# Start-up rework of a fused attention and FFN kernel: weight pieces and DMA order, interleaving of the first two token groups, wide first units in spare PSUM banks, a free list for activation buffers

A Trainium2 kernel in raw Bass for eight cores, reviewed for correctness before it was run.

## The reference

~~~python
import numpy as np
import jax
import jax.numpy as jnp
def _softmax(x, axis=-1):
    return jax.nn.softmax(x, axis=axis)
def _gelu(x):
    return jax.nn.gelu(x, approximate=True)
def _silu(x):
    return jax.nn.silu(x)
def _sigmoid(x):
    return jax.nn.sigmoid(x)
def _layernorm(x, axis=-1, eps=1e-5):
    m = jnp.mean(x, axis=axis, keepdims=True)
    v = jnp.var(x, axis=axis, keepdims=True)
    return (x - m) / jnp.sqrt(v + eps)
def _scatter_add(tgt, idx, src, axis=0):
    return tgt.at[idx].add(src)
def _segment_sum(src, seg, n):
    return jax.ops.segment_sum(src, seg, n)
kernel_name = 'mk_prb_d1_jaxref_1024_3d6b6d'
def setup_inputs(seed: int = 0):
    np.random.seed(seed)
    _w = jnp.asarray
    def _L0_attn_setup():
        import jax, jax.numpy as jnp
        import numpy as np
        D_K = 128
        key = jax.random.key(seed)
        ks = jax.random.split(key, 5)
        B, T, D = (4, 2048, 1024)
        scale = 0.02
        return {'x': jax.random.normal(ks[0], (B, T, D), dtype=jnp.float32), 'Wq': jax.random.normal(ks[1], (D, D_K), dtype=jnp.float32) * scale, 'Wk': jax.random.normal(ks[2], (D, D_K), dtype=jnp.float32) * scale, 'Wv': jax.random.normal(ks[3], (D, D_K), dtype=jnp.float32) * scale, 'Wo': jax.random.normal(ks[4], (D_K, D), dtype=jnp.float32) * scale}
    _L0_attn_in = _L0_attn_setup()
    def _L0_ffn_setup():
        import jax, jax.numpy as jnp
        import numpy as np
        B, S, D_MODEL, D_FF = (4, 2048, 1024, 4096)
        def _quantum_transform(hidden, theta, w_real, w_imag):
            imag = w_imag * jnp.sin(theta + hidden * 0.1)
            quantum_phase = jnp.cos(theta) * w_real + jnp.sin(theta) * w_imag
            return hidden + quantum_phase * imag * 0.1
        key = jax.random.key(seed)
        ks = jax.random.split(key, 8)
        return {'x': jax.random.normal(ks[0], (B, S, D_MODEL), dtype=jnp.float32), 'W1': jax.random.normal(ks[1], (D_MODEL, D_FF), dtype=jnp.float32) * (1.0 / np.sqrt(D_MODEL)), 'b1': jnp.zeros((D_FF,), dtype=jnp.float32), 'quantum_phases': jax.random.normal(ks[2], (D_FF,), dtype=jnp.float32) * (2.0 * np.pi), 'quantum_weights_real': jax.random.normal(ks[3], (D_FF,), dtype=jnp.float32) * 0.1, 'quantum_weights_imag': jax.random.normal(ks[4], (D_FF,), dtype=jnp.float32) * 0.1, 'W2': jax.random.normal(ks[5], (D_FF, D_MODEL), dtype=jnp.float32) * (1.0 / np.sqrt(D_FF)), 'b2': jnp.zeros((D_MODEL,), dtype=jnp.float32)}
    _L0_ffn_in = _L0_ffn_setup()
    _d = {
        "L0_attn_x": _L0_attn_in["x"],
        "L0_attn_Wq": _L0_attn_in["Wq"],
        "L0_attn_Wk": _L0_attn_in["Wk"],
        "L0_attn_Wv": _L0_attn_in["Wv"],
        "L0_attn_Wo": _L0_attn_in["Wo"],
        "L0_ffn_W1": _L0_ffn_in["W1"],
        "L0_ffn_b1": _L0_ffn_in["b1"],
        "L0_ffn_quantum_phases": _L0_ffn_in["quantum_phases"],
        "L0_ffn_quantum_weights_real": _L0_ffn_in["quantum_weights_real"],
        "L0_ffn_quantum_weights_imag": _L0_ffn_in["quantum_weights_imag"],
        "L0_ffn_W2": _L0_ffn_in["W2"],
        "L0_ffn_b2": _L0_ffn_in["b2"],
    }
    _x0 = _d["L0_attn_x"]
    _d["L0_attn_x"] = jax.random.normal(jax.random.fold_in(jax.random.key(seed), 1), (16, 2048, 1024), dtype=_x0.dtype)
    del _x0
    return _d
def reference(L0_attn_x, L0_attn_Wq, L0_attn_Wk, L0_attn_Wv, L0_attn_Wo, L0_ffn_W1, L0_ffn_b1, L0_ffn_quantum_phases, L0_ffn_quantum_weights_real, L0_ffn_quantum_weights_imag, L0_ffn_W2, L0_ffn_b2):
    def _L0_attn_ref(x, Wq, Wk, Wv, Wo):
        import jax, jax.numpy as jnp
        import numpy as np
        D_K = 128
        Q = x @ Wq
        K = x @ Wk
        V = x @ Wv
        d_k = Q.shape[-1]
        logits = jnp.einsum('bqd,bkd->bqk', Q, K) * d_k ** (-0.5)
        T = logits.shape[-1]
        causal = jnp.triu(jnp.ones((T, T), dtype=bool), k=1)
        logits = jnp.where(causal, -jnp.inf, logits)
        attn = jax.nn.softmax(logits, axis=-1)
        out = jnp.einsum('bqk,bkd->bqd', attn, V)
        return out @ Wo
    def _L0_ffn_ref(x, W1, b1, quantum_phases, quantum_weights_real, quantum_weights_imag, W2, b2):
        import jax, jax.numpy as jnp
        import numpy as np
        B, S, D_MODEL, D_FF = (4, 2048, 1024, 4096)
        def _quantum_transform(hidden, theta, w_real, w_imag):
            imag = w_imag * jnp.sin(theta + hidden * 0.1)
            quantum_phase = jnp.cos(theta) * w_real + jnp.sin(theta) * w_imag
            return hidden + quantum_phase * imag * 0.1
        hidden = jnp.einsum('bsd,df->bsf', x, W1) + b1
        q = _quantum_transform(hidden, quantum_phases, quantum_weights_real, quantum_weights_imag)
        act = jax.nn.relu(q)
        return jnp.einsum('bsf,fd->bsd', act, W2) + b2
    x = L0_attn_x
    xn = _layernorm(x, axis=-1)
    x = x + _L0_attn_ref(xn, L0_attn_Wq, L0_attn_Wk, L0_attn_Wv, L0_attn_Wo) + _L0_ffn_ref(xn, L0_ffn_W1, L0_ffn_b1, L0_ffn_quantum_phases, L0_ffn_quantum_weights_real, L0_ffn_quantum_weights_imag, L0_ffn_W2, L0_ffn_b2)
    return x
~~~

## The kernel before

This version passed the check below.

~~~python
import math
import numpy as np
import ml_dtypes
from contextlib import ExitStack
import concourse.bass as bass
import concourse.mybir as mybir
from concourse.bass_utils import run_bass_kernel_spmd
F32 = mybir.dt.float32
BF16 = mybir.dt.bfloat16
AF = mybir.ActivationFunctionType
ALU = mybir.AluOpType
AX = mybir.AxisListType
NCORE = 8
T = 2048
D = 1024
DK = 128
DFF = 4096
NSEQ = 2
NTOK = NSEQ * T
NCD = D // 128
NCF = DFF // 128
GT = 256
NG = NTOK // GT
GPS = T // GT
QSCALE = float(DK) ** -0.5
LNEPS = 1e-5
LAG = 5
NRB = 12
XBAR = 4
WARM = 100
RELU_ACT = 8
PIECES = (1, 1, 1, 1, 2, 2, 2, 2, 4, 4, 4, 4, 4)
NPIECE = len(PIECES)
FIRST = [sum(PIECES[:p]) for p in range(NPIECE)]
PIECE_OF = [p for p in range(NPIECE) for _ in range(PIECES[p])]
MAGIC = 1.5 * 2.0 ** 23
PI_HI = 3.140625
PI_LO = math.pi - PI_HI
class Queue:
    def __init__(self, sem):
        self.sem = sem
        self.count = 0
        self.items = []
        self.passed = {}
    def after(self, *tokens):
        for tok in tokens:
            if tok is None:
                continue
            sem, value = tok
            if self.passed.get(sem.name, 0) >= value:
                continue
            self.passed[sem.name] = value
            self.items.append(lambda e, sem=sem, value=value: e.wait_ge(sem, value))
    def do(self, fn):
        self.items.append(fn)
    def mark(self, fn):
        self.count += 1
        self.items.append(lambda e: fn(e).then_inc(self.sem, 1))
        return (self.sem, self.count)
    def run(self, engine):
        for fn in self.items:
            fn(engine)
class Landing:
    def __init__(self, sem):
        self.sem = sem
        self.n = 0
    def start(self, queue, fn):
        self.n += 16
        queue.do(lambda e: fn(e).then_inc(self.sem, 16))
        return (self.sem, self.n)
def build_nc():
    nc = bass.Bass("TRN2", target_bir_lowering=False)
    def dram(name, shape, dt=F32, kind="ExternalInput"):
        return nc.dram_tensor(name, shape, dt, kind=kind).ap()
    x_in = dram("x", [NTOK, D])
    w1 = dram("w1", [D * DFF])
    w2 = dram("w2", [DFF * D])
    wqkv = dram("wqkv", [128, 3 * NCD * DK])
    wo = dram("wo", [DK, D])
    fpar = dram("fpar", [128, 4 * NCF + 8])
    b2rep = dram("b2rep", [128, D])
    maskd = dram("maskd", [128, 128], BF16)
    idn = dram("idn", [128, 128], BF16)
    out = dram("out", [NTOK, D], kind="ExternalOutput")
    with ExitStack() as ctx:
        def sbuf(name, shape, dt=F32):
            return ctx.enter_context(nc.sbuf_tensor(name, shape, dt))
        def psum(name, shape, dt=F32):
            return ctx.enter_context(nc.psum_tensor(name, shape, dt))
        def sem(name):
            return ctx.enter_context(nc.semaphore(name))
        W1_sb = sbuf("W1_sb", [128, NCD * DFF], BF16)
        W2_sb = sbuf("W2_sb", [128, NCF * D], BF16)
        Wqkv_sb = sbuf("Wqkv_sb", [128, 3 * NCD * DK], BF16)
        Wq_sb, Wk_sb, Wv_sb = (Wqkv_sb[:, i * NCD * DK:(i + 1) * NCD * DK]
                               for i in range(3))
        Wo_sb = sbuf("Wo_sb", [128, D], BF16)
        fp_sb = sbuf("fp_sb", [128, 4 * NCF + 8])
        fc_sb = fp_sb[:, 4 * NCF:4 * NCF + 8]
        Rp_sb = sbuf("Rp_sb", [128, NCF])
        ph_sb = sbuf("ph_sb", [128, NCF])
        idn_sb = sbuf("idn_sb", [128, 128], BF16)
        mask_sb = sbuf("mask_sb", [128, 128], BF16)
        X = [sbuf(f"X{i}", [128, D]) for i in range(5)]
        xn_tm = sbuf("xn_tm", [128, D], BF16)
        xn = [sbuf(f"xn{i}", [128, NCD * GT], BF16) for i in range(3)]
        Q_fm = sbuf("Q_fm", [128, GT], BF16)
        K_fm = sbuf("K_fm", [128, T], BF16)
        V_tm = sbuf("V_tm", [128, T], BF16)
        lg = sbuf("lg", [128, T])
        pr = sbuf("pr", [128, T], BF16)
        pT = sbuf("pT", [128, T], BF16)
        diag = sbuf("diag", [128, 128], BF16)
        o_fm = [sbuf(f"o_fm{i}", [128, GT], BF16) for i in range(2)]
        rb = [sbuf(f"rb{i}", [128, GT], BF16) for i in range(NRB)]
        ss = [sbuf(f"ss{i}", [128, GT], BF16) for i in range(2)]
        u2 = [sbuf(f"u2{i}", [128, GT]) for i in range(2)]
        bn = [sbuf(f"bn{i}", [128, 12]) for i in range(2)]
        mv = [sbuf(f"mv{i}", [128, 2]) for i in range(2)]
        rs = [sbuf(f"rs{i}", [128, 2]) for i in range(2)]
        mx = sbuf("mx", [128, 8])
        sm = [sbuf(f"sm{i}", [128, 2]) for i in range(2)]
        psO = [psum(f"psO{i}", [128, 512]) for i in range(4)]
        psW = [psum(f"psW{i}", [128, 512]) for i in range(2)]
        psA = [psum(f"psA{i}", [128, 512]) for i in range(2)]
        pe = Queue(sem("s_pe"))
        dve = Queue(sem("s_dve"))
        act = Queue(sem("s_act"))
        pool = Queue(sem("s_pool"))
        sp = Queue(sem("s_sp"))
        land = lambda name: Landing(sem(name))
        l_const = land("l_const")
        l_idn = land("l_idn")
        l_mask = land("l_mask")
        l_b2 = [land(f"l_b2_{i}") for i in range(5)]
        l_w1 = [land(f"l_w1_{i}") for i in range(NPIECE)]
        l_w2 = [land(f"l_w2_{i}") for i in range(NPIECE)]
        l_wqkv = land("l_wqkv")
        l_xt = land("l_xt")
        l_pt = land("l_pt")
        l_wo = land("l_wo")
        l_x = [land(f"l_x{i}") for i in range(5)]
        l_o = [[land(f"l_o{i}{h}") for h in range(2)] for i in range(5)]
        t_x = {}
        def load_x(tile, buf, *free):
            sp.after(*free)
            t_x[tile] = l_x[buf].start(sp, lambda e: e.dma_start(
                X[buf][:], x_in[tile * 128:(tile + 1) * 128, :]))
        t_const = l_const.start(act, lambda e: e.dma_start(fp_sb[:], fpar))
        t_idn = l_idn.start(act, lambda e: e.dma_start(idn_sb[:], idn))
        load_x(0, 0)
        load_x(1, 1)
        load_x(2, 2, t_x[1])
        load_x(3, 3)
        t_mask = l_mask.start(sp, lambda e: e.dma_start(mask_sb[:], maskd))
        t_w1, t_w2 = {}, {}
        def load_w1(p):
            cols = NCD * PIECES[p] * 128
            src = w1[FIRST[p] * 128 * D:FIRST[p] * 128 * D + 128 * cols].rearrange(
                "(p c) -> p c", p=128)
            dst = W1_sb[:, FIRST[p] * D:FIRST[p] * D + cols]
            t_w1[p] = l_w1[p].start(pool, lambda e: e.dma_start(dst, src))
        def load_w2(p):
            cols = PIECES[p] * D
            src = w2[FIRST[p] * 128 * D:FIRST[p] * 128 * D + 128 * cols].rearrange(
                "(p c) -> p c", p=128)
            dst = W2_sb[:, FIRST[p] * D:FIRST[p] * D + cols]
            t_w2[p] = l_w2[p].start(pool, lambda e: e.dma_start(dst, src))
        def w1_block(c, k):
            p = PIECE_OF[c]
            at = FIRST[p] * D + (k * PIECES[p] + c - FIRST[p]) * 128
            return W1_sb[:, at:at + 128]
        pool.after(t_x[0])
        load_w1(0)
        load_w1(1)
        t_ones = dve.mark(lambda e: e.memset(diag[:], 1.0))
        pe.after(t_ones)
        def idle_work(n):
            for _ in range(n):
                pe.do(lambda e: e.matmul(psW[1][:, 0:128], diag[:], diag[:], start=True,
                                         stop=True, skip_group_check=True))
        idle_work(WARM)
        b1c = fp_sb[:, 0:NCF]
        thc = fp_sb[:, NCF:2 * NCF]
        wrc = fp_sb[:, 2 * NCF:3 * NCF]
        wic = fp_sb[:, 3 * NCF:4 * NCF]
        tmp = [lg[:, i * NCF:(i + 1) * NCF] for i in range(6)]
        act.do(lambda e: e.preload_act_table_set("trig_and_small"))
        def angles():
            dve.after(t_const)
            k0 = dve.mark(lambda e: e.tensor_scalar(
                tmp[0], thc, 1.0 / math.pi, MAGIC, ALU.mult, ALU.add))
            dve.after(k0)
            k1 = dve.mark(lambda e: e.tensor_scalar(
                tmp[0], tmp[0], MAGIC, None, ALU.subtract))
            dve.after(k1)
            k2 = dve.mark(lambda e: e.scalar_tensor_tensor(
                tmp[1], tmp[0], -PI_HI, thc, ALU.mult, ALU.add))
            dve.after(k2)
            k3 = dve.mark(lambda e: e.scalar_tensor_tensor(
                tmp[1], tmp[0], -PI_LO, tmp[1], ALU.mult, ALU.add))
            act.after(k3)
            act.do(lambda e: e.activation(tmp[2], tmp[1], AF.Sin))
            t_sc = act.mark(lambda e: e.activation(
                tmp[3], tmp[1], AF.Sin, bias=fc_sb[:, 0:1]))
            return t_sc
        def phases(t_sc):
            dve.after(t_sc)
            k4 = dve.mark(lambda e: e.tensor_tensor(tmp[4], tmp[3], wrc, ALU.mult))
            k5 = dve.mark(lambda e: e.tensor_tensor(tmp[5], tmp[2], wic, ALU.mult))
            dve.after(k5)
            k6 = dve.mark(lambda e: e.tensor_tensor(tmp[4], tmp[4], tmp[5], ALU.add))
            dve.after(k6)
            t_rp = dve.mark(lambda e: e.scalar_tensor_tensor(
                Rp_sb[:], tmp[4], 0.1, wic, ALU.mult, ALU.mult))
            t_ph = dve.mark(lambda e: e.scalar_tensor_tensor(
                ph_sb[:], b1c, 0.1, tmp[1], ALU.mult, ALU.add))
            return t_rp, t_ph
        bank_no = [0]
        bank_free = [None, None]
        def take_bank():
            b = bank_no[0] % 2
            bank_no[0] += 1
            return b, bank_free[b]
        t_xn = {}
        xn_buf = [g % 3 for g in range(NG)]
        t_tm_free = {}
        f1_done = {}
        ln_ix = [0]
        def ln_stats(tile, buf):
            i = ln_ix[0] % 2
            ln_ix[0] += 1
            dve.after(t_x[tile])
            dve.do(lambda e: e.bn_stats(bn[i][:, 0:6], X[buf][:, 0:512]))
            t = dve.mark(lambda e: e.bn_stats(bn[i][:, 6:12], X[buf][:, 512:1024]))
            dve.after(t)
            t = dve.mark(lambda e: e.bn_aggr(mv[i][:], bn[i][:]))
            pool.after(t)
            t = pool.mark(lambda e: e.tensor_scalar(
                rs[i][:, 0:1], mv[i][:, 1:2], LNEPS, None, ALU.add))
            pool.after(t, t_const)
            t = pool.mark(lambda e: e.tensor_tensor(
                rs[i][:, 1:2], rs[i][:, 0:1], fc_sb[:, 1:2], ALU.pow))
            return i, t
        def ln_norm(buf, st, tm, tm_key):
            i, t = st
            dve.after(t, t_tm_free.get(tm_key))
            return dve.mark(lambda e: e.tensor_scalar(
                tm, X[buf][:], mv[i][:, 0:1], rs[i][:, 1:2],
                ALU.subtract, ALU.mult))
        def ln_transpose(tile, tm, tm_key, t_norm, copier):
            g, tt = divmod(tile, 2)
            b, free = take_bank()
            ps = psA[b][:].bitcast(BF16)
            pe.after(t_norm, t_idn, free)
            for k in range(NCD):
                fn = lambda e, k=k: e.transpose(
                    ps[:, k * 128:(k + 1) * 128], tm[:, k * 128:(k + 1) * 128],
                    idn_sb[:])
                if k < NCD - 1:
                    pe.do(fn)
            t = pe.mark(fn)
            t_tm_free[tm_key] = t
            copier.after(t, f1_done[g - 3] if g >= 3 else None)
            dst = xn[xn_buf[g]][:].rearrange("p (k n) -> p k n", k=NCD)[
                :, :, tt * 128:(tt + 1) * 128]
            src = ps.rearrange("p (k n) -> p k n", k=NCD)
            t_xn[g, tt] = bank_free[b] = copier.mark(
                (lambda e: e.copy(dst, src)) if copier is act else
                (lambda e: e.tensor_copy(dst, src)))
        def ln_move(tile, t_norm):
            g, tt = divmod(tile, 2)
            dst = xn[xn_buf[g]][:].rearrange("p (k n) -> p k n", k=NCD)[
                :, :, tt * 128:(tt + 1) * 128]
            sp.after(t_norm, f1_done[g - 3] if g >= 3 else None)
            t_xn[g, tt] = t_tm_free["tm"] = l_xt.start(
                sp, lambda e: e.dma_start_transpose(dst, xn_tm[:]))
        t_q, t_k, t_v = {}, {}, {}
        def qk(g):
            b, free = take_bank()
            xg = xn[xn_buf[g]]
            pe.after(t_xn[g, 0], t_xn[g, 1], *wqkv_token, free)
            for col, w in ((0, Wq_sb), (GT, Wk_sb)):
                for k in range(NCD):
                    fn = lambda e, k=k, col=col, w=w: e.matmul(
                        psA[b][:, col:col + GT], w[:, k * DK:(k + 1) * DK],
                        xg[:, k * GT:(k + 1) * GT], start=(k == 0),
                        stop=(k == NCD - 1), skip_group_check=True)
                    if col == 0 or k < NCD - 1:
                        pe.do(fn)
            t = pe.mark(fn)
            pos = (g % GPS) * GT
            act.after(t)
            t_q[g] = act.mark(lambda e: e.activation(
                Q_fm[:], psA[b][:, 0:GT], AF.Copy, scale=QSCALE))
            t_k[g] = bank_free[b] = act.mark(lambda e: e.copy(
                K_fm[:, pos:pos + GT], psA[b][:, GT:2 * GT]))
        def vv(g):
            b, free = take_bank()
            xg = xn[xn_buf[g]]
            pe.after(*wqkv_token, free)
            for tt in range(2):
                for k in range(NCD):
                    fn = lambda e, k=k, tt=tt: e.matmul(
                        psA[b][:, tt * 128:(tt + 1) * 128],
                        xg[:, k * GT + tt * 128:k * GT + (tt + 1) * 128],
                        Wv_sb[:, k * DK:(k + 1) * DK], start=(k == 0),
                        stop=(k == NCD - 1), skip_group_check=True)
                    if tt == 0 or k < NCD - 1:
                        pe.do(fn)
            t = pe.mark(fn)
            pos = (g % GPS) * GT
            act.after(t)
            t_v[g] = bank_free[b] = act.mark(lambda e: e.copy(
                V_tm[:, pos:pos + GT], psA[b][:, 0:GT]))
        state = {"exp": None, "pt": None, "pv": None}
        t_max, t_exp, t_diag, t_pt, t_o = {}, {}, {}, {}, {}
        wo_done = {}
        seg_w = lambda J, si: min((J % 16 + 1) * 128 - si * 512, 512)
        n_seg = lambda J: (J % 16) // 4 + 1
        def logits(J, si):
            g, half = divmod(J, 2)
            w = seg_w(J, si)
            last = si == n_seg(J) - 1
            b, free = take_bank()
            pe.after(t_q[g], t_k[g], t_mask, t_idn, free)
            fn = lambda e: e.matmul(
                psA[b][:, 0:w], Q_fm[:, half * 128:(half + 1) * 128],
                K_fm[:, si * 512:si * 512 + w], start=True, stop=not last,
                skip_group_check=True)
            if last:
                pe.do(fn)
                fn = lambda e: e.matmul(
                    psA[b][:, w - 128:w], idn_sb[:], mask_sb[:], start=False,
                    stop=True, skip_group_check=True)
            t = pe.mark(fn)
            dve.after(t, state["exp"])
            t = dve.mark(lambda e: e.tensor_scalar(
                lg[:, si * 512:si * 512 + w], psA[b][:, 0:w], 1.0, None,
                ALU.mult, ALU.max, accum_out=mx[:, si:si + 1]))
            bank_free[b] = t
            if last:
                dve.after(t)
                t_max[J] = dve.mark(lambda e: e.tensor_reduce(
                    mx[:, 4:5], mx[:, 0:si + 1], AX.X, ALU.max, negate=True))
        def expo(J):
            n = (J % 16 + 1) * 128
            act.do(lambda e: e.preload_act_table_set("exp_and_others"))
            act.after(t_max[J], state["pt"])
            state["exp"] = t_exp[J] = act.mark(lambda e: e.activation(
                pr[:, 0:n], lg[:, 0:n], AF.Exp, bias=mx[:, 4:5],
                accum_out=sm[J % 2][:, 0:1]))
            act.do(lambda e: e.preload_act_table_set("trig_and_small"))
            dve.after(t_exp[J])
            t = dve.mark(lambda e: e.reciprocal(sm[J % 2][:, 1:2], sm[J % 2][:, 0:1]))
            if J >= 2 * (XBAR - 1):
                dve.after(t)
                state["exp"] = t_diag[J] = dve.mark(lambda e: e.tensor_scalar(
                    pr[:, 0:n], pr[:, 0:n], sm[J % 2][:, 1:2], None, ALU.mult))
                return
            dve.after(t, state["pt"])
            t_diag[J] = dve.mark(lambda e: e.tensor_scalar(
                diag[:], idn_sb[:], sm[J % 2][:, 1:2], None, ALU.mult))
        def probs_move(J):
            n = (J % 16 + 1) * 128
            dst = pT[:, 0:n].rearrange("p (c q) -> p c q", q=128)
            sp.after(t_diag[J], state["pv"])
            state["pt"] = t_pt[J, n_seg(J) - 1] = l_pt.start(
                sp, lambda e: e.dma_start_transpose(dst, pr[:, 0:n]))
        def probs_t(J, si):
            w = seg_w(J, si)
            b, free = take_bank()
            pe.after(t_diag[J], free)
            for c in range(w // 128):
                fn = lambda e, c=c: e.matmul(
                    psA[b][:, c * 128:(c + 1) * 128],
                    pr[:, si * 512 + c * 128:si * 512 + (c + 1) * 128],
                    diag[:], start=True, stop=True, skip_group_check=True)
                if c < w // 128 - 1:
                    pe.do(fn)
            state["pt"] = t = pe.mark(fn)
            act.after(t)
            t_pt[J, si] = bank_free[b] = act.mark(lambda e: e.copy(
                pT[:, si * 512:si * 512 + w], psA[b][:, 0:w]))
        def weighted(J):
            g, half = divmod(J, 2)
            qi = J % 16
            b, free = take_bank()
            pe.after(t_pt[J, n_seg(J) - 1], t_v[g], free)
            for c in range(qi + 1):
                fn = lambda e, c=c: e.matmul(
                    psA[b][:, 0:128], V_tm[:, c * 128:(c + 1) * 128],
                    pT[:, c * 128:(c + 1) * 128], start=(c == 0),
                    stop=(c == qi), skip_group_check=True)
                if c < qi:
                    pe.do(fn)
            state["pv"] = t = pe.mark(fn)
            act.after(t, wo_done[g - 2] if g >= 2 else None)
            t_o[J] = bank_free[b] = act.mark(lambda e: e.copy(
                o_fm[g % 2][:, half * 128:(half + 1) * 128], psA[b][:, 0:128]))
        passes = [(0, 0, 3), (1, 0, 5), (0, 3, 9), (1, 5, 12), (0, 9, 16),
                  (1, 12, 20), (0, 16, 25), (1, 20, 29), (0, 25, 32), (1, 29, 32)]
        passes += [(g, 0, NCF) for g in range(2, NG)]
        units = [(g, c, c == a, c == b - 1, b == NCF)
                 for g, a, b in passes for c in range(a, b)]
        NU = len(units)
        t_sin, t_stt, t_relu, t_f2 = {}, {}, {}, {}
        bank_out = [None] * 4
        res = {}
        t_res = {}
        def f1_mm(u, at, n, *ready):
            g, c = units[u][:2]
            xg = xn[xn_buf[g]]
            pe.after(t_w1[PIECE_OF[c]], *ready)
            for k in range(NCD):
                fn = lambda e, k=k: e.matmul(
                    psW[u % 2][:, at:at + n], w1_block(c, k),
                    xg[:, k * GT + at:k * GT + at + n], start=(k == 0),
                    stop=(k == NCD - 1), skip_group_check=True)
                if k < NCD - 1:
                    pe.do(fn)
            return pe.mark(fn)
        def f1(u):
            g, c = units[u][:2]
            if u == 0:
                f1_mm(0, 0, 128, t_xn[0, 0])
                f1_mm(1, 0, 128)
            if u < 2:
                t = f1_mm(u, 128, 128, t_xn[0, 1])
            else:
                t = f1_mm(u, 0, GT, t_xn[g, 0], t_xn[g, 1], t_stt[u - 2])
            f1_done[g] = t
            act.after(t, t_ph, t_stt.get(u - 2))
            t_sin[u] = act.mark(lambda e: e.activation(
                ss[u % 2][:], psW[u % 2][:, 0:GT], AF.Sin, scale=0.1,
                bias=ph_sb[:, c:c + 1]))
            if u >= 1:
                relu(u - 1)
            dve.after(t_sin[u], t_rp, t_relu[u - 2] if 2 <= u < RELU_ACT + 2 else None)
            t_stt[u] = dve.mark(lambda e: e.scalar_tensor_tensor(
                u2[u % 2][:], ss[u % 2][:], Rp_sb[:, c:c + 1],
                psW[u % 2][:, 0:GT], ALU.mult, ALU.add))
        def relu(u):
            if u in t_relu:
                return
            c = units[u][1]
            if u < RELU_ACT:
                act.after(t_stt[u])
                t_relu[u] = act.mark(lambda e: e.activation(
                    rb[u % NRB][:], u2[u % 2][:], AF.Relu, bias=b1c[:, c:c + 1]))
                return
            dve.after(t_stt[u], t_f2.get(u - NRB))
            t_relu[u] = dve.mark(lambda e: e.tensor_scalar(
                rb[u % NRB][:], u2[u % 2][:], b1c[:, c:c + 1], 0.0,
                ALU.add, ALU.max))
        def evict(g, i, done, final):
            tt, h = divmod(i, 2)
            xt = X[res[g][tt]]
            dve.after(done, t_res[g][tt] if final else None)
            partial[g, i] = bank_out[i] = dve.mark(lambda e: e.tensor_tensor(
                xt[:, h * 512:(h + 1) * 512], psO[i][:],
                xt[:, h * 512:(h + 1) * 512], ALU.add))
            return bank_out[i]
        def store(g, i, t):
            tt, h = divmod(i, 2)
            buf = res[g][tt]
            tile = 2 * g + tt
            sp.after(t)
            return l_o[buf][h].start(sp, lambda e: e.dma_start(
                out[tile * 128:(tile + 1) * 128, h * 512:(h + 1) * 512],
                X[buf][:, h * 512:(h + 1) * 512]))
        x_free = []
        partial = {}
        def wo_share(g):
            pe.after(*wo_token, t_o[2 * g], t_o[2 * g + 1])
            for i in range(4):
                tt, h = divmod(i, 2)
                fn = lambda e, i=i, tt=tt, h=h: e.matmul(
                    psO[i][:], o_fm[g % 2][:, tt * 128:(tt + 1) * 128],
                    Wo_sb[:, h * 512:(h + 1) * 512], start=False,
                    stop=False, skip_group_check=True)
                if i < 3:
                    pe.do(fn)
            wo_done[g] = pe.mark(fn)
        def f2(us):
            g = units[us[0]][0]
            first, last, final = units[us[0]][2], units[us[-1]][3], units[us[-1]][4]
            for u in us:
                pe.after(t_relu[u], t_w2[PIECE_OF[units[u][1]]])
            for i in range(4):
                tt, h = divmod(i, 2)
                if first:
                    pe.after(bank_out[i])
                for u in us:
                    c = units[u][1]
                    fn = lambda e, i=i, tt=tt, h=h, u=u, c=c: e.matmul(
                        psO[i][:], rb[u % NRB][:, tt * 128:(tt + 1) * 128],
                        W2_sb[:, c * D + h * 512:c * D + (h + 1) * 512],
                        start=first and u == us[0], stop=last and u == us[-1],
                        skip_group_check=True)
                    if u == us[-1] and (last or i == 3):
                        done = pe.mark(fn)
                    else:
                        pe.do(fn)
                if last:
                    t = evict(g, i, done, final)
                    if final:
                        t = store(g, i, t)
                        if h == 1:
                            buf = res[g][tt]
                            x_free.append((buf, (
                                (l_o[buf][0].sem, l_o[buf][0].n), t)))
            for u in us:
                t_f2[u] = done
        plan = {}
        def at(slot, fn):
            plan.setdefault(slot, []).append(fn)
        ln_state = {}
        def take_x(tile):
            buf, free = x_free.pop(0)
            load_x(tile, buf, *free)
            return buf
        def plan_ln(g):
            base = 32 * (g - 2)
            a, b = 2 * g, 2 * g + 1
            def load(tile):
                ln_state[tile] = 4 if tile == 4 else take_x(tile)
            def stats(tile):
                ln_state[tile] = (ln_state[tile], ln_stats(tile, ln_state[tile]))
            def norm(tile):
                buf, st = ln_state[tile]
                t = ln_norm(buf, st, xn_tm[:], "tm")
                ln_state[tile] = t
                x_free.append((buf, (t,)))
            def trans(tile):
                if tile >= 2 * XBAR:
                    ln_move(tile, ln_state[tile])
                else:
                    ln_transpose(tile, xn_tm[:], "tm", ln_state[tile], dve)
            if a == 4:
                ln_state[a] = 4
            else:
                at(base + 6, lambda: load(a))
            sa, na, lb, ta, sb, nb, tb = {
                2: (21, 22, 23, 25, 30, 31, 33), 3: (12, 13, 15, 30, 20, 31, 33),
            }.get(g, (10, 15, 15, 18, 22, 26, 27))
            at(base + sa, lambda: stats(a))
            at(base + na, lambda: norm(a))
            at(base + lb, lambda: load(b))
            at(base + ta, lambda: trans(a))
            at(base + sb, lambda: stats(b))
            at(base + nb, lambda: norm(b))
            at(base + tb, lambda: trans(b))
        lag = {}
        def plan_tile(J, l0, e0, t0, p0):
            for si in range(n_seg(J)):
                at(l0 + si, lambda si=si: logits(J, si))
                at(t0 + 2 * (si // 2), lambda si=si: probs_t(J, si))
            at(e0, lambda: expo(J))
            at(p0, lambda: weighted(J))
            lag[e0 + 2] = lag[e0 + 3] = 3
            lag[e0 + 4] = lag[e0 + 5] = 4
        def plan_att(g):
            base = 32 * (g - 1)
            a, b = 2 * g, 2 * g + 1
            at(base + 3, lambda: qk(g))
            at(base + 4, lambda: vv(g))
            for si in range(n_seg(a)):
                at(base + 5 + si, lambda si=si: logits(a, si))
                at(base + (16, 18, 20, 21)[si], lambda si=si: logits(b, si))
            at(base + 10, lambda: expo(a))
            at(base + 22, lambda: expo(b))
            at(base + 11, lambda: probs_move(a))
            at(base + 26, lambda: weighted(a))
            at(base + 28, lambda: probs_move(b))
            at(base + 33, lambda: weighted(b))
            few = 2 if a % 16 >= 4 else 3
            for s, e, left in ((12, 14, few), (14, 17, 3), (17, 19, 4),
                               (24, 26, few), (26, 29, 3), (29, 33, 4)):
                for slot in range(base + s, base + e):
                    lag[slot] = left
        def plan_res(g):
            base = 32 * g
            def load(tt):
                res.setdefault(g, []).append(take_x(2 * g + tt))
            for tt in range(2):
                at(base + 16 + 2 * tt, lambda tt=tt: load(tt))
                at(base + 19 + 2 * tt, lambda tt=tt: add_b2(g, tt, t_x[2 * g + tt]))
            at(base + 14, lambda: wo_share(g))
        def add_b2(g, tt, *ready):
            buf = res[g][tt]
            pool.after(*ready)
            t = l_b2[buf].start(pool, lambda e: e.dma_start(
                X[buf][:], b2rep, accum_op=ALU.add))
            t_res.setdefault(g, []).append(t)
        tms = [(xn_tm[:], "tm"), (pr[:, 0:D], "p0"), (pr[:, D:2 * D], "p1"),
               (lg[:, 1024:1536].bitcast(BF16), "lg")]
        sts, norms = {}, {}
        wqkv_token, wo_token = [], []
        def norm(tile):
            norms[tile] = ln_norm(tile, sts[tile], *tms[tile])
        def stats(tile):
            sts[tile] = ln_stats(tile, tile)
        stats(0)
        load_w2(0)
        load_w1(2)
        t_sc = angles()
        stats(1)
        load_w2(1)
        load_w1(3)
        load_w2(2)
        norm(0)
        norm(1)
        ln_transpose(0, *tms[0], norms[0], dve)
        idle_work(8)
        ln_transpose(1, *tms[1], norms[1], act)
        idle_work(6)
        t_rp, t_ph = phases(t_sc)
        stats(2)
        load_w2(3)
        load_w1(4)
        def rest_of_weights():
            load_w2(4)
            for p in range(5, NPIECE):
                load_w1(p)
                load_w2(p)
                if p == 6:
                    wqkv_token.append(l_wqkv.start(
                        pool, lambda e: e.dma_start(Wqkv_sb[:], wqkv)))
                if p == 7:
                    wo_token.append(l_wo.start(
                        pool, lambda e: e.dma_start(Wo_sb[:], wo)))
        at(0, lambda: stats(3))
        at(0, rest_of_weights)
        at(1, lambda: norm(2))
        at(2, lambda: ln_transpose(2, *tms[2], norms[2], act))
        at(2, lambda: norm(3))
        at(13, lambda: load_x(4, 4, t_stt[10]))
        def first_attention():
            state["exp"] = t_rp
            dve.after(t_tm_free["lg"], t_ph)
            state["pt"] = t_tm_free["p1"]
            act.after(t_tm_free["p0"])
        res[0], res[1] = [0, 1], [2, 3]
        for tt in range(2):
            at(56, lambda tt=tt: add_b2(0, tt, partial[0, 2 * tt], partial[0, 2 * tt + 1]))
            at(58, lambda tt=tt: add_b2(1, tt, partial[1, 2 * tt], partial[1, 2 * tt + 1]))
        for g, slot in ((0, 20), (1, 28), (2, 37)):
            at(slot, lambda g=g: qk(g))
            at(slot + 1, lambda g=g: vv(g))
        at(22, first_attention)
        plan_tile(0, 22, 23, 27, 29)
        plan_tile(1, 24, 27, 31, 32)
        plan_tile(2, 33, 34, 38, 39)
        plan_tile(3, 35, 38, 42, 43)
        plan_tile(4, 40, 43, 47, 50)
        plan_tile(5, 48, 54, 58, 62)
        at(43, lambda: wo_share(0))
        at(52, lambda: wo_share(1))
        for slot in range(13):
            lag[slot] = 1 if slot < 3 else 2
        for g in range(2, NG):
            plan_ln(g)
        for g in range(2, NG):
            if g >= XBAR - 1:
                plan_att(g)
            plan_res(g)
        pass_end = [u for u in range(NU) if units[u][3]]
        end_of = [min(e for e in pass_end if e >= u) for u in range(NU)]
        nxt = 0
        for slot in range(NU + 4):
            if slot == 3:
                relu(2)
                ln_transpose(3, *tms[3], norms[3], act)
                f2([2])
                nxt = 3
            if slot < NU:
                f1(slot)
            elif slot == NU:
                relu(NU - 1)
            for fn in plan.pop(slot, []):
                fn()
            while nxt < NU and slot - nxt >= lag.get(slot, LAG):
                end = end_of[nxt]
                if nxt < end - 2 or slot < 3:
                    f2([nxt])
                    nxt += 1
                elif slot >= end + min(3, lag.get(slot, LAG)):
                    f2(list(range(nxt, end + 1)))
                    nxt = end + 1
                else:
                    break
        assert nxt == NU and not plan
        for buf in range(5):
            for h in range(2):
                if l_o[buf][h].n:
                    sp.after((l_o[buf][h].sem, l_o[buf][h].n))
        with nc.Block() as block:
            @block.sync
            def _(e):
                sp.run(e)
            @block.gpsimd
            def _(e):
                pool.run(e)
            @block.vector
            def _(e):
                dve.run(e)
            @block.scalar
            def _(e):
                act.run(e)
            @block.tensor
            def _(e):
                pe.run(e)
    return nc
def kernel(L0_attn_x, L0_attn_Wq, L0_attn_Wk, L0_attn_Wv, L0_attn_Wo,
           L0_ffn_W1, L0_ffn_b1, L0_ffn_quantum_phases,
           L0_ffn_quantum_weights_real, L0_ffn_quantum_weights_imag,
           L0_ffn_W2, L0_ffn_b2):
    f32 = lambda a: np.ascontiguousarray(np.asarray(a, dtype=np.float32))
    x = f32(L0_attn_x)
    wq, wk, wv, wo = f32(L0_attn_Wq), f32(L0_attn_Wk), f32(L0_attn_Wv), f32(L0_attn_Wo)
    w1, w2 = f32(L0_ffn_W1), f32(L0_ffn_W2)
    b2 = f32(L0_ffn_b2)
    def by_piece(w, axes):
        return np.concatenate([np.ascontiguousarray(
            w(slice(128 * FIRST[p], 128 * (FIRST[p] + PIECES[p]))).transpose(axes)
        ).reshape(-1) for p in range(NPIECE)])
    w1r = by_piece(lambda f: w1[:, f].reshape(NCD, 128, -1), (1, 0, 2))
    w2r = by_piece(lambda f: w2[f].reshape(-1, 128, D), (1, 0, 2))
    rows = lambda w: w.reshape(NCD, 128, DK).transpose(1, 0, 2).reshape(128, NCD * DK)
    wqkv = np.ascontiguousarray(np.concatenate([rows(wq), rows(wk), rows(wv)], axis=1))
    per_feat = lambda a: f32(a).reshape(NCF, 128).T
    fpar = np.ascontiguousarray(np.concatenate(
        [per_feat(L0_ffn_b1), per_feat(L0_ffn_quantum_phases),
         per_feat(L0_ffn_quantum_weights_real),
         per_feat(L0_ffn_quantum_weights_imag)], axis=1))
    b2rep = np.ascontiguousarray(np.broadcast_to(b2.reshape(1, D), (128, D)))
    maskd = np.where(np.triu(np.ones((128, 128), dtype=bool), k=1),
                     np.float32(-1e9), np.float32(0.0)).astype(ml_dtypes.bfloat16)
    idn = np.eye(128, dtype=ml_dtypes.bfloat16)
    fcst = np.zeros((128, 8), dtype=np.float32)
    fcst[:, 0] = math.pi / 2
    fcst[:, 1] = -0.5
    fpar = np.ascontiguousarray(np.concatenate([fpar, fcst], axis=1))
    nc = build_nc()
    in_maps = []
    for i in range(NCORE):
        xc = np.ascontiguousarray(x[NSEQ * i:NSEQ * (i + 1)].reshape(NTOK, D))
        in_maps.append({
            "x": xc, "w1": w1r, "w2": w2r, "wqkv": wqkv, "wo": wo,
            "fpar": fpar, "b2rep": b2rep, "maskd": maskd, "idn": idn,
        })
    res = run_bass_kernel_spmd(nc, in_maps, core_ids=list(range(NCORE)))
    outs = [r["out"].reshape(NSEQ, T, D) for r in res.results]
    return np.ascontiguousarray(np.concatenate(outs, axis=0))
~~~

## The change

The change shortens the start of the kernel, where the tensor engine waits for weights. Each FFN weight piece now serves token groups 0 and 1 in alternation, and weight pieces are smaller and issued in the order of use. The first six FFN1 units use the idle `psO` banks and a spare part of `lg`, so they do not wait on two `psW` banks. FFN2 runs in its own order of "turns" with a larger lag, and `rb` buffers come from a free list.

~~~diff
--- before.py
+++ after.py
@@ -26,11 +26,13 @@
 LNEPS = 1e-5
 LAG = 5
 NRB = 12
 XBAR = 4
-WARM = 100
-RELU_ACT = 8
-PIECES = (1, 1, 1, 1, 2, 2, 2, 2, 4, 4, 4, 4, 4)
+WARM = 140
+RELU_ACT = 16
+HEAD = 5
+NWIDE = 6
+PIECES = (1, 1, 1, 1, 1, 1, 2, 2, 2, 2, 2, 4, 4, 4, 4)
 NPIECE = len(PIECES)
 FIRST = [sum(PIECES[:p]) for p in range(NPIECE)]
 PIECE_OF = [p for p in range(NPIECE) for _ in range(PIECES[p])]
 MAGIC = 1.5 * 2.0 ** 23
@@ -145,14 +147,12 @@
         def load_x(tile, buf, *free):
             sp.after(*free)
             t_x[tile] = l_x[buf].start(sp, lambda e: e.dma_start(
                 X[buf][:], x_in[tile * 128:(tile + 1) * 128, :]))
-        t_const = l_const.start(act, lambda e: e.dma_start(fp_sb[:], fpar))
+        t_const = l_const.start(sp, lambda e: e.dma_start(fp_sb[:], fpar))
         t_idn = l_idn.start(act, lambda e: e.dma_start(idn_sb[:], idn))
-        load_x(0, 0)
-        load_x(1, 1)
-        load_x(2, 2, t_x[1])
-        load_x(3, 3)
+        for tile in range(4):
+            load_x(tile, tile)
         t_mask = l_mask.start(sp, lambda e: e.dma_start(mask_sb[:], maskd))
         t_w1, t_w2 = {}, {}
         def load_w1(p):
             cols = NCD * PIECES[p] * 128
@@ -169,16 +169,13 @@
         def w1_block(c, k):
             p = PIECE_OF[c]
             at = FIRST[p] * D + (k * PIECES[p] + c - FIRST[p]) * 128
             return W1_sb[:, at:at + 128]
-        pool.after(t_x[0])
-        load_w1(0)
-        load_w1(1)
         t_ones = dve.mark(lambda e: e.memset(diag[:], 1.0))
         pe.after(t_ones)
         def idle_work(n):
             for _ in range(n):
-                pe.do(lambda e: e.matmul(psW[1][:, 0:128], diag[:], diag[:], start=True,
+                pe.do(lambda e: e.matmul(psO[3][:, 0:128], diag[:], diag[:], start=True,
                                          stop=True, skip_group_check=True))
         idle_work(WARM)
         b1c = fp_sb[:, 0:NCF]
         thc = fp_sb[:, NCF:2 * NCF]
@@ -278,9 +275,9 @@
         t_q, t_k, t_v = {}, {}, {}
         def qk(g):
             b, free = take_bank()
             xg = xn[xn_buf[g]]
-            pe.after(t_xn[g, 0], t_xn[g, 1], *wqkv_token, free)
+            pe.after(t_xn[g, 0], t_xn[g, 1], t_wqkv, free)
             for col, w in ((0, Wq_sb), (GT, Wk_sb)):
                 for k in range(NCD):
                     fn = lambda e, k=k, col=col, w=w: e.matmul(
                         psA[b][:, col:col + GT], w[:, k * DK:(k + 1) * DK],
@@ -297,9 +294,9 @@
                 K_fm[:, pos:pos + GT], psA[b][:, GT:2 * GT]))
         def vv(g):
             b, free = take_bank()
             xg = xn[xn_buf[g]]
-            pe.after(*wqkv_token, free)
+            pe.after(t_wqkv, free)
             for tt in range(2):
                 for k in range(NCD):
                     fn = lambda e, k=k, tt=tt: e.matmul(
                         psA[b][:, tt * 128:(tt + 1) * 128],
@@ -397,63 +394,70 @@
             state["pv"] = t = pe.mark(fn)
             act.after(t, wo_done[g - 2] if g >= 2 else None)
             t_o[J] = bank_free[b] = act.mark(lambda e: e.copy(
                 o_fm[g % 2][:, half * 128:(half + 1) * 128], psA[b][:, 0:128]))
-        passes = [(0, 0, 3), (1, 0, 5), (0, 3, 9), (1, 5, 12), (0, 9, 16),
-                  (1, 12, 20), (0, 16, 25), (1, 20, 29), (0, 25, 32), (1, 29, 32)]
+        passes = [(0, 0, 5), (1, 0, 5), (0, 5, 10), (1, 5, 10), (0, 10, 17),
+                  (1, 10, 17), (0, 17, 25), (1, 17, 25), (0, 25, 32), (1, 25, 32)]
         passes += [(g, 0, NCF) for g in range(2, NG)]
-        units = [(g, c, c == a, c == b - 1, b == NCF)
+        units = [(0, c) for c in range(HEAD)]
+        for c in range(NCF):
+            units.append((1, c))
+            if c + HEAD < NCF:
+                units.append((0, c + HEAD))
+        units += [(g, c) for g in range(2, NG) for c in range(NCF)]
+        NU = len(units)
+        unit_of = {units[u]: u for u in range(NU)}
+        turns = [(unit_of[g, c], c == a, c == b - 1, b == NCF)
                  for g, a, b in passes for c in range(a, b)]
-        NU = len(units)
-        t_sin, t_stt, t_relu, t_f2 = {}, {}, {}, {}
+        wide = psW + psO
+        wide_ss = [ss[0][:], ss[1][:]] + [
+            lg[:, 1536 + 128 * i:1664 + 128 * i].bitcast(BF16) for i in range(NWIDE - 2)]
+        rb_free = [(i, None) for i in range(NRB)]
+        rb_of, rb_ix = {}, {}
+        t_sin, t_stt, t_relu = {}, {}, {}
         bank_out = [None] * 4
         res = {}
         t_res = {}
-        def f1_mm(u, at, n, *ready):
-            g, c = units[u][:2]
+        def f1(u):
+            g, c = units[u]
             xg = xn[xn_buf[g]]
-            pe.after(t_w1[PIECE_OF[c]], *ready)
+            bank = wide[u] if u < NWIDE else psW[u % 2]
+            sines = wide_ss[u] if u < NWIDE else ss[u % 2][:]
+            old = u - NWIDE if u < NWIDE + 2 else u - 2
+            pe.after(t_w1[PIECE_OF[c]], t_xn[g, 0], t_xn[g, 1], t_stt.get(old))
             for k in range(NCD):
                 fn = lambda e, k=k: e.matmul(
-                    psW[u % 2][:, at:at + n], w1_block(c, k),
-                    xg[:, k * GT + at:k * GT + at + n], start=(k == 0),
-                    stop=(k == NCD - 1), skip_group_check=True)
+                    bank[:, 0:GT], w1_block(c, k), xg[:, k * GT:(k + 1) * GT],
+                    start=(k == 0), stop=(k == NCD - 1), skip_group_check=True)
                 if k < NCD - 1:
                     pe.do(fn)
-            return pe.mark(fn)
-        def f1(u):
-            g, c = units[u][:2]
-            if u == 0:
-                f1_mm(0, 0, 128, t_xn[0, 0])
-                f1_mm(1, 0, 128)
-            if u < 2:
-                t = f1_mm(u, 128, 128, t_xn[0, 1])
-            else:
-                t = f1_mm(u, 0, GT, t_xn[g, 0], t_xn[g, 1], t_stt[u - 2])
+            t = pe.mark(fn)
             f1_done[g] = t
-            act.after(t, t_ph, t_stt.get(u - 2))
+            act.after(t, t_ph, t_stt.get(old))
             t_sin[u] = act.mark(lambda e: e.activation(
-                ss[u % 2][:], psW[u % 2][:, 0:GT], AF.Sin, scale=0.1,
-                bias=ph_sb[:, c:c + 1]))
+                sines, bank[:, 0:GT], AF.Sin, scale=0.1, bias=ph_sb[:, c:c + 1]))
             if u >= 1:
                 relu(u - 1)
-            dve.after(t_sin[u], t_rp, t_relu[u - 2] if 2 <= u < RELU_ACT + 2 else None)
+            dve.after(t_sin[u], t_rp, t_relu[u - 2] if on_act(u - 2) else None)
             t_stt[u] = dve.mark(lambda e: e.scalar_tensor_tensor(
-                u2[u % 2][:], ss[u % 2][:], Rp_sb[:, c:c + 1],
-                psW[u % 2][:, 0:GT], ALU.mult, ALU.add))
+                u2[u % 2][:], sines, Rp_sb[:, c:c + 1],
+                bank[:, 0:GT], ALU.mult, ALU.add))
+        def on_act(u):
+            return 0 <= u < RELU_ACT and u % 2 == 0
         def relu(u):
-            if u in t_relu:
-                return
             c = units[u][1]
-            if u < RELU_ACT:
-                act.after(t_stt[u])
+            i, free = rb_free.pop(0)
+            rb_of[u] = rb[i]
+            if on_act(u):
+                act.after(t_stt[u], free)
                 t_relu[u] = act.mark(lambda e: e.activation(
-                    rb[u % NRB][:], u2[u % 2][:], AF.Relu, bias=b1c[:, c:c + 1]))
-                return
-            dve.after(t_stt[u], t_f2.get(u - NRB))
-            t_relu[u] = dve.mark(lambda e: e.tensor_scalar(
-                rb[u % NRB][:], u2[u % 2][:], b1c[:, c:c + 1], 0.0,
-                ALU.add, ALU.max))
+                    rb_of[u][:], u2[u % 2][:], AF.Relu, bias=b1c[:, c:c + 1]))
+            else:
+                dve.after(t_stt[u], free)
+                t_relu[u] = dve.mark(lambda e: e.tensor_scalar(
+                    rb_of[u][:], u2[u % 2][:], b1c[:, c:c + 1], 0.0,
+                    ALU.add, ALU.max))
+            rb_ix[u] = i
         def evict(g, i, done, final):
             tt, h = divmod(i, 2)
             xt = X[res[g][tt]]
             dve.after(done, t_res[g][tt] if final else None)
@@ -471,9 +475,9 @@
                 X[buf][:, h * 512:(h + 1) * 512]))
         x_free = []
         partial = {}
         def wo_share(g):
-            pe.after(*wo_token, t_o[2 * g], t_o[2 * g + 1])
+            pe.after(t_wo, t_o[2 * g], t_o[2 * g + 1])
             for i in range(4):
                 tt, h = divmod(i, 2)
                 fn = lambda e, i=i, tt=tt, h=h: e.matmul(
                     psO[i][:], o_fm[g % 2][:, tt * 128:(tt + 1) * 128],
@@ -481,21 +485,22 @@
                     stop=False, skip_group_check=True)
                 if i < 3:
                     pe.do(fn)
             wo_done[g] = pe.mark(fn)
-        def f2(us):
+        def f2(ns):
+            us = [turns[n][0] for n in ns]
             g = units[us[0]][0]
-            first, last, final = units[us[0]][2], units[us[-1]][3], units[us[-1]][4]
+            first, last, final = turns[ns[0]][1], turns[ns[-1]][2], turns[ns[-1]][3]
             for u in us:
                 pe.after(t_relu[u], t_w2[PIECE_OF[units[u][1]]])
             for i in range(4):
                 tt, h = divmod(i, 2)
                 if first:
-                    pe.after(bank_out[i])
+                    pe.after(bank_out[i] if ns[0] else t_stt.get(2 + i))
                 for u in us:
                     c = units[u][1]
                     fn = lambda e, i=i, tt=tt, h=h, u=u, c=c: e.matmul(
-                        psO[i][:], rb[u % NRB][:, tt * 128:(tt + 1) * 128],
+                        psO[i][:], rb_of[u][:, tt * 128:(tt + 1) * 128],
                         W2_sb[:, c * D + h * 512:c * D + (h + 1) * 512],
                         start=first and u == us[0], stop=last and u == us[-1],
                         skip_group_check=True)
                     if u == us[-1] and (last or i == 3):
@@ -510,10 +515,13 @@
                             buf = res[g][tt]
                             x_free.append((buf, (
                                 (l_o[buf][0].sem, l_o[buf][0].n), t)))
             for u in us:
-                t_f2[u] = done
+                rb_free.append((rb_ix[u], done))
+            for fn in after_turn.pop(ns[-1], []):
+                fn()
         plan = {}
+        after_turn = {}
         def at(slot, fn):
             plan.setdefault(slot, []).append(fn)
         ln_state = {}
         def take_x(tile):
@@ -550,17 +558,19 @@
             at(base + ta, lambda: trans(a))
             at(base + sb, lambda: stats(b))
             at(base + nb, lambda: norm(b))
             at(base + tb, lambda: trans(b))
+        def usual_lag(slot):
+            return max(LAG, min(10, 10 - (slot - 36) // 5))
         lag = {}
         def plan_tile(J, l0, e0, t0, p0):
             for si in range(n_seg(J)):
                 at(l0 + si, lambda si=si: logits(J, si))
                 at(t0 + 2 * (si // 2), lambda si=si: probs_t(J, si))
             at(e0, lambda: expo(J))
             at(p0, lambda: weighted(J))
-            lag[e0 + 2] = lag[e0 + 3] = 3
-            lag[e0 + 4] = lag[e0 + 5] = 4
+            for slot, less in ((2, 2), (3, 2), (4, 1), (5, 1)):
+                lag[e0 + slot] = usual_lag(e0 + slot) - less
         def plan_att(g):
             base = 32 * (g - 1)
             a, b = 2 * g, 2 * g + 1
             at(base + 3, lambda: qk(g))
@@ -595,57 +605,58 @@
             t_res.setdefault(g, []).append(t)
         tms = [(xn_tm[:], "tm"), (pr[:, 0:D], "p0"), (pr[:, D:2 * D], "p1"),
                (lg[:, 1024:1536].bitcast(BF16), "lg")]
         sts, norms = {}, {}
-        wqkv_token, wo_token = [], []
         def norm(tile):
             norms[tile] = ln_norm(tile, sts[tile], *tms[tile])
         def stats(tile):
             sts[tile] = ln_stats(tile, tile)
+        t_sc = angles()
+        pool.after(t_sc)
+        for p in range(4):
+            load_w1(p)
         stats(0)
-        load_w2(0)
-        load_w1(2)
-        t_sc = angles()
+        load_w1(4)
+        t_rp, t_ph = phases(t_sc)
         stats(1)
-        load_w2(1)
-        load_w1(3)
-        load_w2(2)
+        load_w1(5)
+        load_w1(6)
         norm(0)
         norm(1)
-        ln_transpose(0, *tms[0], norms[0], dve)
+        ln_transpose(0, *tms[0], norms[0], act)
         idle_work(8)
-        ln_transpose(1, *tms[1], norms[1], act)
-        idle_work(6)
-        t_rp, t_ph = phases(t_sc)
+        ln_transpose(1, *tms[1], norms[1], dve)
+        idle_work(10)
         stats(2)
-        load_w2(3)
-        load_w1(4)
-        def rest_of_weights():
-            load_w2(4)
-            for p in range(5, NPIECE):
-                load_w1(p)
-                load_w2(p)
-                if p == 6:
-                    wqkv_token.append(l_wqkv.start(
-                        pool, lambda e: e.dma_start(Wqkv_sb[:], wqkv)))
-                if p == 7:
-                    wo_token.append(l_wo.start(
-                        pool, lambda e: e.dma_start(Wo_sb[:], wo)))
-        at(0, lambda: stats(3))
-        at(0, rest_of_weights)
-        at(1, lambda: norm(2))
+        load_w2(0)
+        stats(3)
+        norm(2)
+        norm(3)
+        for p in (7, -1, -2, -3, -4, 8, 9):
+            load_w1(p) if p > 0 else load_w2(-p)
+        t_wqkv = l_wqkv.start(pool, lambda e: e.dma_start(Wqkv_sb[:], wqkv))
+        for p in (-5, -6, 10, -7, 11):
+            load_w1(p) if p > 0 else load_w2(-p)
+        t_wo = l_wo.start(pool, lambda e: e.dma_start(Wo_sb[:], wo))
+        for p in (-8, -9, -10, 12, -11, 13, -12, 14, -13, -14):
+            load_w1(p) if p > 0 else load_w2(-p)
+        for slot in range(1, HEAD):
+            at(slot, lambda: idle_work(8))
         at(2, lambda: ln_transpose(2, *tms[2], norms[2], act))
-        at(2, lambda: norm(3))
+        at(3, lambda: ln_transpose(3, *tms[3], norms[3], act))
         at(13, lambda: load_x(4, 4, t_stt[10]))
         def first_attention():
             state["exp"] = t_rp
             dve.after(t_tm_free["lg"], t_ph)
             state["pt"] = t_tm_free["p1"]
             act.after(t_tm_free["p0"])
         res[0], res[1] = [0, 1], [2, 3]
-        for tt in range(2):
-            at(56, lambda tt=tt: add_b2(0, tt, partial[0, 2 * tt], partial[0, 2 * tt + 1]))
-            at(58, lambda tt=tt: add_b2(1, tt, partial[1, 2 * tt], partial[1, 2 * tt + 1]))
+        turn_of = {p: sum(b - a for _, a, b in passes[:p]) for p in range(11)}
+        for g, p in ((0, 6), (1, 7)):
+            after_turn[turn_of[p] + 2] = [lambda g=g: wo_share(g)]
+            after_turn[turn_of[p + 1] - 1] = [lambda g=g: [
+                add_b2(g, tt, partial[g, 2 * tt], partial[g, 2 * tt + 1])
+                for tt in range(2)]]
         for g, slot in ((0, 20), (1, 28), (2, 37)):
             at(slot, lambda g=g: qk(g))
             at(slot + 1, lambda g=g: vv(g))
         at(22, first_attention)
@@ -654,44 +665,35 @@
         plan_tile(2, 33, 34, 38, 39)
         plan_tile(3, 35, 38, 42, 43)
         plan_tile(4, 40, 43, 47, 50)
         plan_tile(5, 48, 54, 58, 62)
-        at(43, lambda: wo_share(0))
-        at(52, lambda: wo_share(1))
-        for slot in range(13):
-            lag[slot] = 1 if slot < 3 else 2
+        for slot in range(64):
+            lag.setdefault(slot, usual_lag(slot))
         for g in range(2, NG):
             plan_ln(g)
         for g in range(2, NG):
             if g >= XBAR - 1:
                 plan_att(g)
             plan_res(g)
-        pass_end = [u for u in range(NU) if units[u][3]]
-        end_of = [min(e for e in pass_end if e >= u) for u in range(NU)]
+        pass_end = [n for n in range(NU) if turns[n][2]]
+        end_of = [min(e for e in pass_end if e >= n) for n in range(NU)]
         nxt = 0
         for slot in range(NU + 4):
-            if slot == 3:
-                relu(2)
-                ln_transpose(3, *tms[3], norms[3], act)
-                f2([2])
-                nxt = 3
             if slot < NU:
                 f1(slot)
             elif slot == NU:
                 relu(NU - 1)
             for fn in plan.pop(slot, []):
                 fn()
             while nxt < NU and slot - nxt >= lag.get(slot, LAG):
                 end = end_of[nxt]
-                if nxt < end - 2 or slot < 3:
-                    f2([nxt])
-                    nxt += 1
-                elif slot >= end + min(3, lag.get(slot, LAG)):
-                    f2(list(range(nxt, end + 1)))
-                    nxt = end + 1
-                else:
+                ns = [nxt] if nxt < end - 2 else list(range(nxt, end + 1))
+                if len(ns) > 1 and slot < end + min(3, lag.get(slot, LAG)):
                     break
-        assert nxt == NU and not plan
+                assert all(turns[n][0] < slot for n in ns)
+                f2(ns)
+                nxt = ns[-1] + 1
+        assert nxt == NU and not plan and not after_turn
         for buf in range(5):
             for h in range(2):
                 if l_o[buf][h].n:
                     sp.after((l_o[buf][h].sem, l_o[buf][h].n))
~~~

## The check

The check is the build for the chip, then a run in the instruction-level simulator with its race detector on. The run must end, and the outputs must be finite and agree with the reference within bounds. The ways it can end:

A. it passes
B. a data race: two accesses to the same memory (SBUF, PSUM or DRAM) that nothing orders, a PSUM bank conflict among them
C. a semaphore race: a wait that different increments can meet, or an increment or clear that is not ordered with a wait and can change what the wait sees
D. deadlock or hang: instructions wait on each other for ever, whether the build finds the cycle, the simulator stops, or the run times out
E. NaN or inf turns up in an output or on the way
F. wrong values: finite, but they differ from the reference by more than the check allows
G. a read of memory that was never written or still holds another tile's data, or an access out of bounds
H. the build refuses the kernel: no space, an operand or instruction that the hardware rules do not allow, or a check of the builder such as low-precision accumulation
I. the chip stops the program with an error

## The review, before the run

**Deadlock.** Every `after` takes a token that an earlier `mark` or `start` returned, and each queue runs in emission order. Emission order is therefore a valid execution order, and no cycle can form. What remains is whether each token exists at emission and whether the lists and asserts hold.

**Turn order against unit order.** Units are (0,c)=c for c<5, (0,c)=2c-4 after that, (1,c)=5+2c up to c=27, then 32+c. A turn's unit runs at most 4 ahead of its turn number (turns 9, 19, 33, 49 are units 13, 23, 37, 53).
- The scheduler, worked by hand, issues these end groups: [2-4] at slot 12, [7-9] at 17, [12-14] at 22, [17-19] at 25, [24-26] at 34.
- It continues with [31-33] at 40, [39-41] at 46, [47-49] at 54, [54-56] at 59 and [61-63] at 66.
- The tightest are unit 53 at slot 54 and unit 58 at slot 59. `assert all(turns[n][0] < slot for n in ns)` holds.

**`rb_free`.** Entering slot s, `relu(s-1)` needs s - nxt ≤ 12. The largest value found is 10 (slots 10, 25 and 34 among them), so the pop never meets an empty list. The popped token is the PE token of the `f2` that last read the buffer. ACT or DVE waits for it through `after(t_stt[u], free)`.

**Wide banks.** Units 0-5 use `psW[0..1]` and `psO[0..3]`.
- Units 6 and 7 wait for `t_stt[0]` and `t_stt[1]`; unit 8 waits for `t_stt[6]`. These are the right last readers of both the bank and the sine buffer.
- The first FFN2 turn waits `t_stt.get(2 + i)` before writing `psO[i]`, which matches `wide[2 + i]`. The DVE token follows the ACT sine, so both readers are covered.
- `idle_work` writes `psO[3]` before slot 0 and in slots 1-4 only, on PE, before unit 5 starts there with `start=True`. No other engine reads that bank earlier.

**`lg` sharing.** Angle temporaries use columns 0-191, tile 3's normalised copy 1024-1535, the wide sines 1536-2047 (128 fp32 = 256 bf16 each). They are disjoint. Logits reach column 1536 only from J=12, on DVE, which has already waited for those sines.

**`u2`.** Even units below 16 use ACT relu. `t_relu[u - 2] if on_act(u - 2)` protects the rewrite, unit 16 included. Odd ones stay on DVE in order.

**`diag`.** Idle matmuls in slots 3-4 come after the `p1` token, but DVE rewrites `diag` only after it has waited for PE's `logits(0)` at slot 22.

**Wo share and b2.**
- `turn_of[6]`=34 and `turn_of[7]`=42. `wo_share(0)` follows turn 36 (slot 45) and `wo_share(1)` follows turn 44 (slot 51), each inside its group's open pass.
- `t_o[0..3]` exist by slot 43, and `wo_done[0]` exists before `weighted(4)` at slot 50.
- `add_b2` follows turns 41 and 49, when `partial` is set. The final evict, which waits for `t_res`, is the next to touch those X buffers. All four keys are hit as `ns[-1]`.

**X buffers.** The free order becomes 0, 1, 4, 2, 3 from slot 66. Loads at 70, 79, 80 and 82 always find an entry.

**LayerNorm scratch.** `stats(2)` and `stats(3)` use indices 0 and 1 after `norm(0)` and `norm(1)` have waited for Pool. They do not overwrite live values.

**xn reuse.** Tile 6 is transposed into `xn[0]` at slot 62 under `f1_done[0]`, which is unit 58 by then.

**Weights.** Pieces sum to 32, the direct calls and the signed lists together load all 15 of each kind, and each has its own semaphore. Host packing uses the same `PIECES` and `FIRST`.

**Constants.** `fpar` moves to the sync queue. DVE and Pool wait for `t_const`, and ACT is ordered through `k3`.

**Numerics.** The arithmetic is unchanged; only the grouping of fp32 partial sums differs.

The place deserving the least trust is the split between turn order and unit order, with `psO` lent to FFN1. The counts above close it.

Chances: A 0.90, B 0.03, C 0.005, D 0.015, E 0.005, F 0.02, G 0.01, H 0.01, I 0.005.

Forecast: A

## The result

The version failed with a data race.

~~~text
RaceCondition: Single-core race (core 0)
WRITE(u21) without proper synchronization with prior op READ(u21) which is DVE instruction #30, but this WRITE is only synchronized with DVE instructions through #29.
Prior Instruction I-705 : DVE TensorScalarPtr out=[dt.bfloat16@rb1_set:[[256, 128], [1, 256]]] in=[dt.float32@u21_set:[[256, 128], [1, 256]], dt.float32@fp_sb_set+1:[[136, 128], [1, 1]], 0] op0=AluOpType.add reverse0=False op1=AluOpType.max reverse1=False apply_transpose=False is_tensor_scalar_addr=False is_scalar_tensor_tensor=False is_tensor_tensor_scan=False negate_second_output=False  update:S[s_dve]++1
Current Instruction I-709 : DVE TensorScalarPtr out=[dt.float32@u21_set:[[256, 128], [1, 256]]] in=[dt.bfloat16@lg_set+3328:[[4096, 128], [1, 256]], dt.float32@Rp_sb_set+3:[[32, 128], [1, 1]], dt.float32@psO1_set:[[512, 128], [1, 256]]] op0=AluOpType.mult reverse0=False op1=AluOpType.add reverse1=False apply_transpose=False is_tensor_scalar_addr=False is_scalar_tensor_tensor=True is_tensor_tensor_scan=False negate_second_output=False  update:S[s_dve]++1
~~~

## The repair

A later version passed the same check. Against the failing version:

~~~diff
--- before.py
+++ after.py
@@ -437,7 +437,7 @@
                 sines, bank[:, 0:GT], AF.Sin, scale=0.1, bias=ph_sb[:, c:c + 1]))
             if u >= 1:
                 relu(u - 1)
-            dve.after(t_sin[u], t_rp, t_relu[u - 2] if on_act(u - 2) else None)
+            dve.after(t_sin[u], t_rp, t_relu[u - 2] if 2 <= u < RELU_ACT + 2 else None)
             t_stt[u] = dve.mark(lambda e: e.scalar_tensor_tensor(
                 u2[u % 2][:], sines, Rp_sb[:, c:c + 1],
                 bank[:, 0:GT], ALU.mult, ALU.add))
~~~

## Why

**The two instructions.** The tool names `u21`, which is `u2[1]`, the buffer of odd units. The read, I-705, has output `rb1_set`, and its scalar is column 1 of `fp_sb`, so it is the Relu of unit 1, (0,1). The write, I-709, has scalar `Rp_sb_set+3`, bank `psO1` (`wide[3]`) and `lg_set+3328`. That offset is fp32 column 1664, which is `wide_ss[3]`. It is the `scalar_tensor_tensor` of unit 3.

**The count on DVE.**
- One `memset` and four ops of `angles` make 5.
- `stats(0)` makes 8, `phases` 13 and `stats(1)` 16.
- Two norms make 18, and the copy of `ln_transpose(1, ...)` makes 19.
- `stats(2)` and `stats(3)` make 25, and two norms make 27.
- Then #28 is the stt of unit 0, #29 the stt of unit 1, #30 `relu(1)`, #31 the stt of unit 2 and #32 the stt of unit 3.

`relu(1)` waits for `t_stt[1]`, so DVE has observed its own work through #29. Nothing before #32 makes it observe #30, which is what the message says.

**The missing wait.** The line is `dve.after(t_sin[u], t_rp, t_relu[u - 2] if on_act(u - 2) else None)`. For u=3, `on_act(1)` is false because 1 is odd, so no wait on `relu(1)` is emitted. `t_sin[3]` does not help. It comes before `relu(2)` on ACT, and `t_stt.get(old)` with old = -3 is None.

**Why the earlier version was ordered.** There, units below 8 all had their Relu on ACT, and `2 <= u < RELU_ACT + 2` waited for each. From unit 10 on, `relu(u - 1)` ran on DVE just before the stt of unit u and waited for `t_stt[u-1]`. That token is marked after `relu(u-2)`, so it covered the read by accident.

The change alternates engines. For odd u from 3 to 15, `relu(u-2)` is on DVE but `relu(u-1)` is on ACT, so the wait for `t_stt[u-1]` is made by ACT and DVE makes none that covers `relu(u-2)`. Against the earlier version, u up to 9 lost the explicit wait and u from 11 to 15 lost the implicit cover. At u=17, `relu(16)` is back on DVE and covers `relu(15)`.

By reading, the units 3, 5, 7, 9, 11, 13 and 15 all lack the wait. The evict at slot 12 waits for PE work on units 2 to 4, which is too old to help unit 13. The run reported only unit 3.

**The repair.** The one changed line waits for `t_relu[u - 2]` for every u from 2 to 17, whichever engine ran it. For u=3 this is a DVE wait on `s_dve` at 26: #30 less the four unmarked `bn_stats`. For u=17 the `passed` table drops the wait as already met. From u=18 the line asks for no such wait, and two consecutive DVE Relus give the implicit cover, as they do at u=17. This is a real ordering on the completion of the read, not a way round the check. The wait meets an earlier instruction of the same queue, so it cannot deadlock.

The weight order, the turns, the `rb` free list and the wide banks are unchanged between the failing and the passing version, so the repair did not need them changed.

**Not settled.** Whether the values in `u2[1]` were ever wrong was not shown; the run stopped at the race report.

## On a chip

Harm on a chip is doubtful and was not run. The Trainium skill's "VectorE: DVE Perf Modes" page measures stale same-engine read-after-write with no semaphore, says one intervening DVE op removes it, and describes a pipeline flush after each op. Here the hazard is write-after-read and the stt of unit 2 lies in between, a case that the page does not measure, so the missing wait may trouble only the checker.

## The review in hindsight

The review missed the fault in its paragraph on `u2`: "Odd ones stay on DVE in order." It took program order on one engine as enough, without asking which wait DVE performs on its own semaphore.

It checked the even half correctly, "unit 16 included", and then treated the `else None` branch as needing nothing. Writing out the DVE queue for units 1 to 3 would have shown the gap: stt 1, wait for stt 1, `relu(1)`, stt 2, stt 3, with no `s_dve` wait after `relu(1)`.

Two things in the code pointed there. The kernel waits on its own DVE tokens throughout, for example `dve.after(k0)` and `dve.after(t_stt[u], free)`. The diff also replaced a condition that had covered every Relu of units 0 to 7 with one that skips the odd units, while moving the Relus of units 1, 3, 5 and 7 to DVE and those of units 8, 10, 12 and 14, with the `dve.after(t_stt[...])` that came with them, to ACT.

The forecast A at 0.90 and B at 0.03 rest on that step. The effort went into turn order, `rb_free` and the lent banks, which the passing repair leaves as they are.

## What to carry to other kernels

When work alternates between two engines, list for each engine the waits that left with the moved instruction. A wait for one buffer may have been the only thing that ordered the reuse of another. For every rewrite of a buffer, name the token or explicit drain that covers its last reader, even when reader and writer are both DVE instructions, since this check's race detector does not accept program order there. Treat a condition that drops a wait for "same engine" as a claim to prove against the queue, instruction by instruction.
